# A change to a kernel

A Trainium2 kernel in raw Bass. Each change is traced through the code before it is run; then its result is given, and at the end why.

## The inputs

From the reference program:

~~~python
kernel_name = 'mk_conv_attn_hybrid_d2_conv_nhwc96_34fee0'
~~~

The reference program's inputs, by name, type and shape:

~~~text
x: float32 [8, 56, 56, 96]
L0_conv_ln1_w: float32 [96]
L0_conv_ln1_b: float32 [96]
L0_conv_in_proj_w: float32 [384, 96]
L0_conv_conv_w: float32 [192, 1, 3, 3]
L0_conv_conv_b: float32 [192]
L0_conv_x_proj_w: float32 [4, 38, 192]
L0_conv_dt_proj_w: float32 [4, 192, 6]
L0_conv_dt_proj_b: float32 [4, 192]
L0_conv_A_logs: float32 [768, 16]
L0_conv_Ds: float32 [768]
L0_conv_out_norm_w: float32 [192]
L0_conv_out_norm_b: float32 [192]
L0_conv_out_proj_w: float32 [96, 192]
L0_conv_ln2_w: float32 [96]
L0_conv_ln2_b: float32 [96]
L0_conv_fc1_w: float32 [384, 96]
L0_conv_fc1_b: float32 [384]
L0_conv_fc2_w: float32 [96, 384]
L0_conv_fc2_b: float32 [96]
L1_attn_Wqkv: float32 [96, 288]
L1_attn_bqkv: float32 [288]
L1_attn_Wff: float32 [96, 96]
L1_attn_bff: float32 [96]
L1_ffn_W1: float32 [384, 96]
L1_ffn_b1: float32 [384]
L1_ffn_W2: float32 [96, 384]
L1_ffn_b2: float32 [96]
~~~

## The kernel

This version passes the check below. Parts that the changes do not touch are left out, as marked.

~~~python
from contextlib import ExitStack
import concourse.bass as bass
from concourse import mybir
from concourse.bass import ds
F32 = mybir.dt.float32
BF16 = mybir.dt.bfloat16
F16 = mybir.dt.float16
E5M2 = mybir.dt.float8e5
ALU = mybir.AluOpType
ACT = mybir.ActivationFunctionType
AX_X = mybir.AxisListType.X
C = 96
D = 192
N = 16
K = 4
R = 6
H = W = 56
L = H * W
B = 8
PAIRS = B // 2
HID = 4 * C
TILES = 3
PE_TILES = (0, 2)
TOK = 112
BLK = L // TOK
CH = 4 * TOK
NCH = L // CH
RCH = 7 * W
NRCH = L // RCH
T = 2 * RCH
NT = L // T
STEPS = K * NT
UPS = TILES * N
UB = 4
AHEAD = 4
NB = N // UB
WP = W + 2
PIECES = 2 + TILES
REP = 3 * 2 * N
LOW = REP + 2 * R
LOG_MAX = 64.0
def build(nc, a, out):
    with ExitStack() as ctx:
        def sb(name, shape, dt=F32):
            return ctx.enter_context(nc.sbuf_tensor(name, shape, dt))
        def sem(name):
            return ctx.enter_context(nc.semaphore(name))
        ps = ctx.enter_context(nc.psum_tensor("ps", [128, 8, 512], F32))
        ident = sb("ident", [128, 128])
# ... lines 50 to 59 left out
        chan = sb("chan", [128, TILES, 16])
# ... lines 61 to 83 left out
        xconv = sb("xconv", [128, TILES, L])
        yscan = sb("yscan", [128, TILES, L])
        ARENA = 22850
        arena = sb("arena", [128, ARENA])
        def cut(at, parts, shape, dt=F32):
            n = 1
            for s in shape:
                n *= s
            words = n if dt == F32 else (n + 1) // 2 if dt in (BF16, F16) else (n + 3) // 4
            end = at + words
            assert end <= ARENA, (end, ARENA)
            v = arena[0:parts, at:end]
            if dt != F32:
                v = v.bitcast(dt)[:, 0:n]
            if len(shape) > 1:
                names = "abcd"[:len(shape)]
                v = v.rearrange(f"p ({' '.join(names)}) -> p {' '.join(names)}",
                                **{x: s for x, s in zip(names[1:], shape[1:])})
            return v, end
        xn, at = cut(0, C, [2 * L])
        xt_a = xconv[0:TOK].rearrange("q t l -> q (t l)")[:, 0:2 * BLK * C].rearrange("q (g c) -> q g c", c=C)
        sq_a, at = cut(at, TOK, [2 * BLK, C])
        xpad0, at = cut(at, 128, [H + 2, WP])
        xpad1, at = cut(at, 128, [H + 2, WP])
        xpad = [xpad0, xpad1]
        stat_a, at = cut(at, TOK, [4, 2 * BLK])
        stage_a, at = cut(at, TOK, [2, 4, C])
        dA, at = cut(0, 128, [2, T])
        dBx, at = cut(at, 128, [UB, T])
        hst, at = cut(at, 128, [UB, T])
        prod, at = cut(at, 128, [2, T])
        b_sb, at = cut(at, 128, [2, T])
        dt, at = cut(at, 128, [TILES, T])
        u, at = cut(at, 128, [TILES, T])
        sp_abs, at = cut(at, 128, [T])
        sp_exp, at = cut(at, 128, [T])
        sp_ln, at = cut(at, 128, [T])
        sp_relu, at = cut(at, 128, [T])
        lowrank, at = cut(at, LOW, [T])
        bc, at = cut(at, 96, [2, 2, T], BF16)
        sp_hi, at = cut(at, 96, [T], BF16)
        sp_r1, at = cut(at, 96, [T])
        sp_mid, at = cut(at, 96, [T], BF16)
        xT, at = cut(0, C + 1, [2, L])
        xt, at = cut(at, TOK, [2, BLK, C])
        sq_c0, at = cut(at, 128, [TILES, RCH])
# ... lines 130 to 132 left out
        gate, at = cut(at, 128, [TILES, CH])
        cen, at = cut(at, TOK, [8, C + 1])
        sqt, at = cut(at, TOK, [8, C])
        stat, at = cut(at, TOK, [4, 8])
        lnT, at = cut(at, C + 1, [2, CH])
        gated, _ = cut(at, 128, [TILES, CH])
        hid, at = cut(at, 128, [3, 2, CH])
        y16, at_q = cut(at, 128, [2 * 3, CH], F16)
        xq, at = cut(at_q, C, [2, CH], E5M2)
        hq, at = cut(at, 128, [2 * 3, CH], E5M2)
        o_st, at = cut(at, TOK, [8, C])
        gram_sb, at = cut(gate_at, C + 1, [2, C + 1])
        att1, at = cut(at, C + 1, [2, C])
        att2, at = cut(at, C, [2, C])
        att3 = att1[0:C]
        att_w, at = cut(at, C + 1, [2, C])
        o16, at = cut(at, TOK, [8, C], F16)
        xn_dram = nc.dram_tensor("xn_scratch", [C, 2 * L], F32, kind="Internal").ap()
# ... lines 151 to 155 left out
        ln1_step = sem("ln1_step")
# ... lines 157 to 165 left out
        padded = sem("padded")
        diag_ready = sem("diag_ready")
        conv_ready = sem("conv_ready")
        conv_step = sem("conv_step")
        silu_done = sem("silu_done")
# ... lines 171 to 242 left out
        def open_engine(eng):
            passed[eng.engine] = sem(f"passed_{len(passed)}")
        def apart(eng):
            eng.sem_inc(passed[eng.engine], 1)
        def end_phase(eng, p, i):
            apart(eng)
            eng.drain().then_inc(phase_done, 1)
            eng.wait_ge(phase_done, p * 15 + 5 * (i + 1))
            apart(eng)
        def slot(buf, par, *rest):
            if isinstance(par, int):
                return buf[(slice(None), par, *rest)]
            v = buf[(slice(None), ds(par, 1), *rest)]
            return v.rearrange("p a n -> p (a n)")
        def view(buf, t, k, c):
            at = c if k < 2 else NT - 1 - c
            if k % 2 == 0:
                return buf[:, t, ds(at * T, T)]
            return buf[:, t, :].rearrange("p (h w) -> p w h", w=W)[:, ds(at * (T // H), T // H), :]
        def timed(ap, k):
            if k < 2:
                return ap
            return ap[:, ::-1] if len(ap.shape) == 2 else ap[:, ::-1, ::-1]
        halves_of = (slice(0, 64), slice(64, 128))
        def wide(ap):
            return ap.rearrange("p (w h) -> p w h", h=H)
        def two(bank, n=RCH, parts=128):
            return ps[0:parts, bank:bank + 2, 0:n]
        def halves(ap):
            return ap.rearrange("p (a n) -> p a n", a=2)
        def tokens(bank):
            return ps[0:TOK, bank, 0:4 * C].rearrange("q (n c) -> q n c", n=4)
# ... lines 275 to 297 left out
            def load_tokens(p):
                for s in range(2):
                    sp.dma_start(xt_a[:, s * BLK:(s + 1) * BLK, :],
                                 tok_in[:, ds(p * 2 * BLK + s * BLK, BLK), :]).then_inc(x_loaded[s], 16)
# ... lines 302 to 327 left out
        def _(pool):
            open_engine(pool)
            def rstd(of, into, ready, done, value):
                pool.wait_ge(ready, value)
                apart(pool)
                pool.tensor_tensor(into, of, neg_half[:].to_broadcast([TOK, of.shape[1]]), ALU.pow).then_inc(done, 1)
            pool.wait_ge(rounded, ROUNDED)
            with pool.Fori(0, PAIRS) as p:
# ... lines 336 to 339 left out
                def scaled(k, c, t, group):
                    pool.wait_ge(dt_ready, group + 2)
                    apart(pool)
                    order = wide if k % 2 else (lambda v: v)
                    pool.tensor_tensor(order(timed(u[:, t, :], k)), order(timed(dt[:, t, :], k)),
                                       view(xconv, t, k, c), ALU.mult).then_inc(u_ready, 1)
                def units(base, t, b, prepare=None):
                    for j in range(UB):
                        n = base + b * UB + j
                        pool.wait_ge(b_copied, n + 2)
                        pool.wait_ge(h_ready, n + 1)
                        pool.tensor_tensor(dBx[:, j, :], u[:, t, :], b_sb[:, j % 2, :],
                                           ALU.mult).then_inc(dbx_ready, 1)
                        if prepare and j == 1:
                            prepare()
                def step_body(k, c, nxt):
                    step = p * STEPS + k * NT + c
                    def following():
                        if t < TILES - 1:
                            scaled(k, c, t + 1, step * TILES + t + 1)
                        elif nxt:
                            scaled(*nxt, 0, (step + 1) * TILES)
# ... lines 362 to 383 left out
        def _(act):
# ... lines 385 to 387 left out
            act.activation(negA[:], negA[:], ACT.Exp).then_inc(decay_exp, 1)
            with act.Fori(0, PAIRS) as p:
                for s in range(2):
                    here = slice(s * BLK, (s + 1) * BLK)
                    act.wait_ge(ln1_centred, p * 2 + s + 1)
                    act.activation(sq_a[:, here], xt_a[:, here], ACT.Square).then_inc(ln1_squared, 1)
                with act.Fori(0, NCH) as q:
                    for i in range(2):
                        act.wait_ge(ln1_turned, p * 2 * NCH + q * 2 + (i + 3))
                        apart(act)
                        act.activation(xn[:, ds(q * 2 * CH + i * CH, CH)], ps[0:C, i, 0:CH], ACT.Identity,
                                       bias=cvec[:, 1:2], scale=cvec[:, 0:1]).then_inc(xn_ready, 1)
                for tile in range(2):
                    t = PE_TILES[tile]
                    with act.Fori(0, NRCH // 2) as q:
                        for i in range(2):
                            act.wait_ge(conv_ready, (p * 2 + tile) * NRCH + q * 2 + (i + 1))
                            apart(act)
                            act.activation(xconv[:, t, ds(q * 2 * RCH + i * RCH, RCH)], ps[:, 4 + i, 0:RCH],
                                           ACT.Silu, bias=chan[:, t, 0:1]).then_inc(silu_done, 1)
                    if tile == 0:
                        act.wait_ge(conv_step, p * 9 + 9)
                        apart(act)
                        act.activation(xconv[:, 1], xconv[:, 1], ACT.Silu, bias=chan[:, 1, 0:1])
                end_phase(act, p, 0)
                act.preload_act_table_set("natural_log_exp_and_others")
                def softplus_act(j, k, t, step):
                    group = step * TILES + t
                    bias = dtb[:, k, t:t + 1]
                    if j == 0:
                        act.wait_ge(prep_ready, step * PIECES + t + 3)
                        act.wait_ge(dt_ready, group + 1)
                        act.activation(halves(sp_abs), two(prep_bank), ACT.Abs, bias=bias).then_inc(sp_act, 1)
                        act.activation(halves(sp_relu), two(prep_bank), ACT.Relu, bias=bias).then_inc(prep_free, 1)
                    if j == 1:
                        act.wait_ge(sp_act, group * 4 + 1)
                        act.activation(sp_exp, sp_abs, ACT.Exp, scale=-1.0).then_inc(sp_act, 1)
                    if j == 2:
                        act.wait_ge(sp_act, group * 4 + 2)
                        act.activation(sp_abs, sp_exp, ACT.Copy, bias=1.0).then_inc(sp_act, 1)
                        act.activation(sp_ln, sp_exp, ACT.Ln, bias=1.0).then_inc(sp_act, 1)
                def split_act_part(j, step, which):
                    n = step * 2 + which
                    if j == 0:
                        act.wait_ge(prep_ready, step * PIECES + which + 1)
                        act.wait_ge(split_dve, n * 2 + 1)
                        if which == 0:
                            act.activation(halves(lowrank), two(prep_bank, parts=LOW), ACT.Copy).then_inc(low_ready, 1)
                        act.activation(halves(sp_hi), two(prep_bank, parts=REP), ACT.Copy).then_inc(split_act, 1)
                    if j == UB - 1:
                        act.wait_ge(split_dve, n * 2 + 2)
                        act.activation(sp_mid, sp_r1, ACT.Copy).then_inc(split_act, 1)
                def units(base, k, t, b, prepare=None):
                    for j in range(UB):
                        n = base + b * UB + j
                        act.wait_ge(b_ready, n + 1)
                        act.wait_ge(dbx_ready, n + 1)
                        act.activation(halves(b_sb[:, j % 2, :]), two(b_bank), ACT.Copy).then_inc(b_copied, 1)
                        act.wait_ge(h_ready, n + UB - 1)
                        apart(act)
                        act.activation(dA[:, j % 2, :], dt[:, t, :], ACT.Exp,
                                       scale=negA[:, ds(b * UB + (k * UPS + t * N + j), 1)]).then_inc(dA_ready, 1)
                        if prepare:
                            prepare(j)
                def step_body(k, c, nxt):
                    step = p * STEPS + k * NT + c
                    def early(j):
                        if t == 0:
                            softplus_act(j - 1, k, 1, step)
                        elif nxt and t == 1:
                            split_act_part(j - 1 if j < UB - 1 else j, step + 1, 0)
                        elif nxt:
                            softplus_act(j - 1, nxt[0], 0, step + 1)
                    def late(j):
                        if t == 0:
                            softplus_act(j, k, 2, step)
                        elif nxt and t == 1:
                            split_act_part(j, step + 1, 1)
# ... lines 466 to 483 left out
                with act.Fori(0, NRCH // 2) as q:
# ... lines 485 to 496 left out
                    for i in range(2):
                        act.wait_ge(var_ready, it + (i + 1))
                        act.activation(sq_c[i][:, 0:2], ps[:, 4 * i + 2:4 * i + 4, 0:RCH], ACT.Ln,
                                       bias=eps_col[:, 0:1]).then_inc(ln_taken, 1)
                        for s in range(2):
                            act.activation(sq_c[i][halves_of[s], 2], ps[halves_of[s], 4 * i + 2 + s, 0:RCH], ACT.Ln,
                                           bias=eps_col[halves_of[s], 0:1]).then_inc(ln_taken, 1)
                    for i in range(2):
                        act.wait_ge(ln_taken, (it + (i + 1)) * 3 + 1)
                        act.activation(sq_c[i], sq_c[i], ACT.Exp, scale=-0.5).then_inc(rstd_ready, 1)
                    for i in range(2):
                        act.wait_ge(norm_scaled, it + (i + 3))
                        apart(act)
                        for t in range(TILES):
                            cols = yscan[:, t, ds(q * 2 * RCH + i * RCH, RCH)]
                            act.activation(cols, cols, ACT.Identity, bias=chan[:, t, 3:4],
                                           scale=chan[:, t, 2:3]).then_inc(norm_done, 1)
                def gate_act(it):
                    act.wait_ge(z_ready, it + 1)
                    act.activation(gate, ps[:, 0:3, 0:CH], ACT.Silu).then_inc(gate_ready, 1)
                def mlp_act(q, more):
                    it = p * NCH + q
                    for s in range(2):
                        act.wait_ge(ln2_turned, it * 2 + (s + 1))
                        act.activation(lnT[0:C, s], ps[0:C, 5 + s, 0:CH], ACT.Identity,
                                       bias=cvec[:, 3:4], scale=cvec[:, 2:3]).then_inc(ln2_affine, 1)
                    for s in range(2):
                        act.wait_ge(fc1_ready, it * 2 + (s + 1))
                        for m in range(3):
                            act.activation(hid[:, m, s], ps[:, m + 3 * s, 0:CH], ACT.Gelu_apprx_tanh,
                                           bias=b_f1[:, m:m + 1]).then_inc(gelu_ready, 1)
                    if more:
                        gate_act(it + 1)
# ... lines 530 to 539 left out
                def staged_act(q):
                    it = (p * NCH + q) * 2
                    for s in range(2):
                        act.wait_ge(att_out, it + (s + 1))
                        apart(act)
                        act.activation(lnT[:, s], xT[:, s, ds(q * CH, CH)], ACT.Copy).then_inc(att_staged, 1)
                def quantised_act(q):
                    it = (p * NCH + q) * 2
                    for s in range(2):
                        act.wait_ge(ffn_turned, it + (s + 1))
                        apart(act)
                        act.activation(xq[:, s], ps[0:C, 6 + s, 0:CH], ACT.Copy, saturate=False).then_inc(q_in, 1)
                def ffn_act(q, left):
                    it = (p * NCH + q) * 2
                    for s in range(2):
                        act.wait_ge(q_fc1, it + (s + 1))
                        act.activation(y16[:, 3 * s:3 * s + 3], ps[:, 3 * s:3 * s + 3, 0:CH], ACT.Copy).then_inc(q_fc1_half, 1)
                    if left > 1:
                        staged_act(q + 2)
                    if left:
                        quantised_act(q + 1)
                    for s in range(2):
                        act.wait_ge(q_fc2, it + (s + 1))
                        act.activation(o16[:, 4 * s:4 * s + 4], tokens(3 * s), ACT.Copy).then_inc(q_fc2_half, 1)
# ... lines 564 to 572 left out
        def _(dve):
            open_engine(dve)
            dve.wait_ge(loaded, 16 * len(loads))
            dve.tensor_scalar(negA[:], negA[:], LOG_MAX, None, ALU.min).then_inc(rounded, 1)
            dve.tensor_copy(q_w1[:], staged_w1, saturate=False).then_inc(rounded, 1)
            dve.tensor_copy(q_w2[:], staged_w2, saturate=False).then_inc(rounded, 1)
# ... lines 579 to 584 left out
            dve.memset(neg_half[:], -0.5).then_inc(rounded, 1)
            dve.tensor_reduce(chan[:, :, 1], dsk[:], AX_X, ALU.add).then_inc(rounded, 1)
            dve.wait_ge(rounded, 11)
            dve.tensor_copy(q_b1[:], q_b1r[:]).then_inc(rounded, 1)
            dve.tensor_copy(q_b2[:], q_b2r[:]).then_inc(rounded, 1)
            dve.wait_ge(decay_exp, 1)
            dve.tensor_scalar(negA[:], negA[:], -1.0, None, ALU.mult).then_inc(rounded, 1)
            for counter, ahead in credits:
                dve.sem_inc(counter, ahead)
            with dve.Fori(0, PAIRS) as p:
                images = [slice(s * BLK, (s + 1) * BLK) for s in range(2)]
                step = p * LN1_STEPS
                for s, here in enumerate(images):
                    xx, mean = xt_a[:, here, :], stat_a[:, 0, here]
                    dve.wait_ge(x_loaded[s], p * 16 + 16)
                    dve.tensor_reduce(mean, xx, AX_X, ALU.add).then_inc(ln1_step, 1)
                    dve.wait_ge(ln1_step, step + 2 * s + 1)
                    dve.tensor_scalar(mean, mean, 1.0 / C, None, ALU.mult).then_inc(ln1_step, 1)
                    dve.wait_ge(ln1_step, step + 2 * s + 2)
                    dve.tensor_tensor(xx, xx, mean.unsqueeze(2).to_broadcast([TOK, BLK, C]),
                                      ALU.subtract).then_inc(ln1_centred, 1)
                for t in PE_TILES:
                    for tap in range(9):
                        dve.tensor_scalar(yscan[:, t, tap * 128:(tap + 1) * 128], ident[:],
                                          chan[:, t, 4 + tap:5 + tap], None, ALU.mult).then_inc(diag_ready, 1)
                for s, here in enumerate(images):
                    var = stat_a[:, 1, here]
                    dve.wait_ge(ln1_squared, p * 2 + s + 1)
                    dve.tensor_reduce(var, sq_a[:, here], AX_X, ALU.add).then_inc(ln1_step, 1)
                    dve.wait_ge(ln1_step, step + s + 5)
                    dve.tensor_scalar(var, var, 1.0 / C, 1e-5, ALU.mult, ALU.add).then_inc(ln1_var, 1)
                for n, v in enumerate(xpad):
                    dve.memset(v[:, 0:H + 2:H + 1, :], 0.0).then_inc(ln1_step, 1)
                    dve.wait_ge(ln1_step, step + n + 7)
                    dve.memset(v[:, :, 0:WP:W + 1], 0.0)
                dve.wait_ge(ln1_rstd, p * 2 + 2)
                apart(dve)
                with dve.Fori(0, NCH) as q:
                    for i in range(2):
                        dve.wait_ge(ln1_turned, p * 2 * NCH + q * 2 + (i + 1))
                        dve.tensor_tensor(stage_a[:, i], xt_a[:, ds(q * 8 + i * 4, 4), :],
                                          stat_a[:, 2, ds(q * 8 + i * 4, 4)].unsqueeze(2).to_broadcast([TOK, 4, C]),
                                          ALU.mult).then_inc(ln1_scaled, 1)
                for t in range(TILES):
                    if t == 2:
                        out1 = xconv[:, 1, :].rearrange("p (h w) -> p h w", w=W)
                        dve.wait_ge(padded, (p * TILES + 2) * NRCH + 2)
                        apart(dve)
                        for tap in range(9):
                            dy, dx = divmod(tap, 3)
                            src, weight = xpad1[:, dy:dy + H, dx:dx + W], chan[:, 1, 4 + tap:5 + tap]
                            if tap == 0:
                                dve.tensor_scalar(out1, src, weight, None, ALU.mult).then_inc(conv_step, 1)
                            else:
                                dve.wait_ge(conv_step, p * 9 + tap)
                                dve.scalar_tensor_tensor(out1, src, weight, out1, ALU.mult, ALU.add).then_inc(conv_step, 1)
                        dve.wait_ge(conv_ready, p * 2 * NRCH + NRCH)
                        apart(dve)
                    with dve.Fori(0, NRCH // 2) as q:
                        for i in range(2):
                            dve.wait_ge(inproj_ready, (p * TILES + t) * NRCH + q * 2 + i + 1)
                            apart(dve)
                            dve.tensor_copy(xpad[t % 2][:, ds(q * 14 + i * 7 + 1, 7), 1:1 + W],
                                            ps[:, 2 + i, 0:RCH].rearrange("p (h w) -> p h w", w=W)).then_inc(padded, 1)
                end_phase(dve, p, 0)
                def softplus_dve(j, t, step):
                    group = step * TILES + t
                    if j == 2:
                        dve.wait_ge(sp_act, group * 4 + 4)
                        dve.scalar_tensor_tensor(sp_abs, sp_abs, -1.0, sp_exp, ALU.add, ALU.subtract).then_inc(sp_dve, 1)
                        dve.tensor_tensor(sp_relu, sp_ln, sp_relu, ALU.add).then_inc(sp_dve, 1)
                    if j == 3:
                        dve.wait_ge(sp_dve, group * 2 + 2)
                        dve.tensor_tensor(dt[:, t, :], sp_relu, sp_abs, ALU.subtract).then_inc(dt_ready, 1)
                def split_dve_part(j, par, step, which):
                    n = step * 2 + which
                    if j == 0:
                        dve.wait_ge(split_act, n * 2 + 1)
                        dve.scalar_tensor_tensor(halves(sp_r1), halves(sp_hi), split_mask[:, 0:1],
                                                 two(prep_bank, parts=REP), ALU.mult, ALU.add).then_inc(split_dve, 1)
                    if j == 3:
                        dve.wait_ge(split_act, n * 2 + 2)
                        dve.scalar_tensor_tensor(slot(bc, par, which), sp_mid, split_mask[:, 1:2], sp_r1,
                                                 ALU.mult, ALU.add).then_inc(split_dve, 1)
                def scan(n, j, col):
                    dve.wait_ge(dA_ready, n + 1)
                    dve.wait_ge(dbx_ready, n + 3)
                    dve.wait_ge(prod_ready, n + 1)
                    dve.tensor_tensor_scan(hst[:, j, :], dA[:, j % 2, :], dBx[:, j, :],
                                           carry[:, ds(col, 1)], ALU.mult, ALU.add).then_inc(h_ready, 1)
                def times_c(n, j, col, kept):
                    dve.wait_ge(h_ready, n + 1 + UB)
                    apart(dve)
                    dve.tensor_copy(carry[:, ds(col, 1)], hst[:, j, T - 1:T] if kept else zero_col[:])
                    dve.wait_ge(c_ready, n + 1)
                    dve.wait_ge(prod_used, n + 1)
                    dve.tensor_tensor(halves(prod[:, j % 2, :]), halves(hst[:, j, :]), two(c_bank),
                                      ALU.mult).then_inc(prod_ready, 1)
                def add_y(k, c, t, n):
                    dve.wait_ge(prod_used, n + 2)
# ... lines 685 to 692 left out
                    if k == 0:
                        dve.scalar_tensor_tensor(dst, halves(view(xconv, t, k, c)), chan[:, t, 1:2], src,
                                                 ALU.mult, ALU.add).then_inc(y_added, 1)
                    else:
                        dve.tensor_tensor(dst, dst, src, ALU.add).then_inc(y_added, 1)
                def units(base, col, b, kept, prepare=None):
                    for j in range(UB):
                        if not (isinstance(b, int) and b == 0 and j < 2):
                            scan(base + b * UB + j, j, b * UB + (col + j))
                            times_c(base + b * UB + (j - 1), (j - 1) % UB, b * UB + (col + j - 1), kept)
                        if prepare:
                            prepare(j)
                def step_body(k, c, nxt):
                    step = p * STEPS + k * NT + c
                    def early(j):
                        if t == 0:
                            softplus_dve(j, 1, step)
                        elif nxt and t == 1:
                            split_dve_part(j - 1 if j < UB - 1 else j, (c + 1) % 2, step + 1, 0)
                        elif nxt:
                            softplus_dve(j, 0, step + 1)
                    def late(j):
                        if t == 0:
                            softplus_dve(j, 2, step)
                        elif nxt and t == 1:
                            split_dve_part(j, (c + 1) % 2, step + 1, 1)
# ... lines 719 to 768 left out
                def ln_tokens(steps, done, src, ready, n, gram=None):
                    def four(buf, s):
                        return buf[:, 4 * s:4 * s + 4]
                    def wide_stat(row, s):
                        return four(stat[:, row, :], s).unsqueeze(2).to_broadcast([TOK, 4, C])
# ... lines 774 to 796 left out
                    for s in range(2):
                        dve.wait_ge(ln_rstd, n * 2 + (s + 1))
                        dve.tensor_tensor(four(body, s), four(body, s), wide_stat(2, s), ALU.mult).then_inc(ready, 1)
                dve.memset(xT[C:C + 1, :, :], 1.0).then_inc(ones_set, 1)
                dve.memset(cen[:, :, C:C + 1], 1.0).then_inc(ones_set, 1)
                dve.wait_ge(ones_set, p * 2 + 2)
                dve.wait_ge(c_loaded, p * 32 + 32)
                dve.wait_ge(norm_done, (p * NRCH + NRCH) * TILES)
                apart(dve)
                def gated_dve(q):
                    it = p * NCH + q
                    dve.wait_ge(gate_ready, it + 1)
                    dve.tensor_tensor(gated, gate, yscan[:, :, ds(q * CH, CH)], ALU.mult).then_inc(gated_ready, 1)
                def mlp_dve(q, more):
                    it = p * NCH + q
                    done = it * LN_STEPS
                    def res(s):
                        return xt[:, s, ds(q * 4, 4), :]
                    for s in range(2):
                        dve.wait_ge(outproj_ready, it * 2 + (s + 1))
                        dve.tensor_tensor(res(s), res(s), tokens(3 + s), ALU.add).then_inc(ln_step, 1)
                    ln_tokens(ln_step, done + 2, res, ln2_ready, p * 3 * NCH + q * 2, it * 2)
                    for s in range(2):
                        dve.wait_ge(fc2_ready, it * 2 + (s + 1))
                        dve.tensor_tensor(res(s), res(s), tokens((6, 3)[s]), ALU.add).then_inc(ln_step, 1)
                    for s in range(2):
                        dve.wait_ge(ln_step, done + (s + 13))
                        dve.tensor_tensor(res(s), res(s), b_f2[:].unsqueeze(1).to_broadcast([TOK, 4, C]),
                                          ALU.add).then_inc(ln_step, 1)
                    ln_tokens(ln_step, done + 16, res, tok_ready, p * 3 * NCH + q * 2 + 1)
                    if more:
# ... lines 828 to 832 left out
                def pair_of(bank, parts, n=C, pitch=C):
                    return ps[0:parts, bank, 0:2 * pitch].rearrange("p (s n) -> p s n", s=2)[:, :, 0:n]
# ... lines 835 to 839 left out
                dve.tensor_tensor(att2, pair_of(1, C), hmask[:].unsqueeze(1).to_broadcast([C, 2, C]),
                                  ALU.mult).then_inc(att_dve, 1)
                dve.wait_ge(att_pe, p * 4 + 3)
                dve.tensor_copy(att3, pair_of(2, C)).then_inc(att_dve, 1)
                dve.wait_ge(att_pe, p * 4 + 4)
                dve.tensor_tensor(att_w, pair_of(3, C + 1), b_ff[:].unsqueeze(1).to_broadcast([C + 1, 2, C]),
                                  ALU.add).then_inc(att_dve, 1)
                def attended_dve(q):
                    it = p * NCH + q
                    def res(s):
                        return xt[:, s, ds(q * 4, 4), :]
                    for s in range(2):
                        dve.wait_ge(att_out, it * 2 + (s + 3))
                        dve.tensor_tensor(res(s), res(s), tokens(6 + s), ALU.add).then_inc(att_step, 1)
                    ln_tokens(att_step, it * ATT_STEPS + 2, res, ffn_ready, p * 3 * NCH + 2 * NCH + q)
                def hidden_dve(q):
                    it = p * NCH + q
                    for s in range(2):
                        dve.wait_ge(q_fc1_half, it * 2 + (s + 1))
                        for m in range(3):
                            dve.tensor_scalar(y16[:, m + 3 * s], y16[:, m + 3 * s], q_b1[:, m:m + 1], None,
                                              ALU.add).then_inc(hidden_step, 1)
                    for s in range(2):
                        dve.wait_ge(hidden_step, it * 6 + (3 * s + 3))
                        apart(dve)
                        dve.tensor_scalar(hq[:, 3 * s:3 * s + 3], y16[:, 3 * s:3 * s + 3], 0.0, None, ALU.max,
                                          saturate=False).then_inc(q_hidden, 1)
                def result_dve(q):
                    it = p * NCH + q
                    for s in range(2):
                        here = o16[:, 4 * s:4 * s + 4]
                        dve.wait_ge(q_fc2_half, it * 2 + (s + 3))
                        dve.tensor_tensor(here, here, q_b2[:].unsqueeze(1).to_broadcast([TOK, 4, C]),
                                          ALU.add).then_inc(result_step, 1)
                    dve.wait_ge(stored, it * 32 + 1)
                    for s in range(2):
                        dve.wait_ge(result_step, it * 2 + (1 + s))
                        dve.tensor_tensor(o_st[:, 4 * s:4 * s + 4], xt[:, s, ds(q * 4, 4), :], o16[:, 4 * s:4 * s + 4],
                                          ALU.add).then_inc(result_ready, 1)
                attended_dve(0)
                attended_dve(1)
# ... lines 881 to 890 left out
        def _(pe):
            open_engine(pe)
            pe.wait_ge(loaded, 16 * len(loads))
            pe.wait_ge(rounded, ROUNDED)
            with pe.Fori(0, PAIRS) as p:
                with pe.Fori(0, NCH) as q:
                    for i in range(2):
                        pe.wait_ge(ln1_scaled, p * 2 * NCH + q * 2 + (i + 1))
                        pe.wait_ge(xn_ready, p * 2 * NCH + q * 2 + (i + 1))
                        for j in range(4):
                            mm = pe.transpose(ps[0:C, i, j * TOK:(j + 1) * TOK], stage_a[:, i, j, :],
                                              ident[0:TOK, 0:TOK])
                        mm.then_inc(ln1_turned, 1)
                pe.wait_ge(xn_ready, p * 2 * NCH + 2 * NCH + 2)
                pe.wait_ge(diag_ready, p * 18 + 18)
                apart(pe)
                def in_proj(t):
                    with pe.Fori(0, NRCH // 2) as q:
                        for i in range(2):
                            pe.wait_ge(padded, (p * TILES + t) * NRCH + q * 2 + (i + 1))
                            col = q * 2 * RCH + i * RCH
                            dst = ps[:, 2 + i, 0:RCH]
                            if t < 2:
                                mm = pe.matmul(dst, w_in[:, 0:128], xn[:, ds(col + t * L, RCH)], start=True, stop=True)
                            else:
                                pe.matmul(dst, w_x2[:, 0, :], xn[:, ds(col, RCH)], start=True, stop=False)
                                mm = pe.matmul(dst, w_x2[:, 1, :], xn[:, ds(col + L, RCH)], start=False, stop=True)
                            mm.then_inc(inproj_ready, 1)
                for tile, t in enumerate(PE_TILES):
                    in_proj(t)
                    if t == 0:
                        in_proj(1)
                    pe.wait_ge(padded, (p * TILES + t) * NRCH + NRCH + 2)
                    apart(pe)
                    with pe.Fori(0, NRCH // 2) as q:
                        for i in range(2):
                            pe.wait_ge(silu_done, (p * 2 + tile) * NRCH + q * 2 + (i + 1))
                            for tap in range(9):
                                dy, dx = divmod(tap, 3)
                                mm = pe.matmul(ps[:, 4 + i, 0:RCH].rearrange("p (h w) -> p h w", w=W),
                                               yscan[:, t, tap * 128:(tap + 1) * 128],
                                               xpad[t % 2][:, ds(q * 14 + (i * 7 + dy), 7), dx:dx + W],
                                               start=(tap == 0), stop=(tap == 8))
                            mm.then_inc(conv_ready, 1)
                end_phase(pe, p, 0)
                def xproj(h, k, c, step, which):
                    if h == 0:
                        if which == 0:
                            pe.wait_ge(prep_free, step * TILES + 1)
                        else:
                            pe.wait_ge(split_dve, step * 4 + 2)
                    lo, n = (0, LOW) if which == 0 else (LOW, REP)
                    dst = timed(ps[0:n, prep_bank + (h if k < 2 else 1 - h), 0:RCH], k)
                    for t in range(TILES):
                        mm = pe.matmul(dst, w_xp[:, k, t, lo:lo + n], half_view(k, c, t, h),
                                       start=(t == 0), stop=(t == TILES - 1))
                    if h == 1:
                        mm.then_inc(prep_ready, 1)
                def half_view(k, c, t, h):
                    v = view(xconv, t, k, c)
                    return v[:, h * (T // H // 2):(h + 1) * (T // H // 2), :] if k % 2 else v[:, h * RCH:(h + 1) * RCH]
                def dtproj(h, k, t, step):
                    if h == 0:
                        if t == 0:
                            pe.wait_ge(split_dve, step * 4 + 4)
                        else:
                            pe.wait_ge(prep_free, step * TILES + t + 1)
                        pe.wait_ge(low_ready, step + 1)
                    mm = pe.matmul(ps[:, prep_bank + h, 0:RCH], w_dt[:, k, t, :],
                                   lowrank[:, h * RCH:(h + 1) * RCH], start=True, stop=True)
                    if h == 1:
                        mm.then_inc(prep_ready, 1)
                def spread(n, idx, par, which):
                    bank, done, free = ((b_bank, b_ready, b_copied), (c_bank, c_ready, prod_ready))[which]
                    pe.wait_ge(free, n + (1 if which == 0 else UB))
                    if isinstance(idx, int):
                        pick = sel[:, idx % UPS, :]
                    else:
                        pick = sel[:, ds(idx, 1), :].rearrange("p a c -> p (a c)")
                    for h in range(2):
                        mm = pe.matmul(ps[:, bank + h, 0:RCH], pick,
                                       slot(bc, par, which, slice(h * RCH, (h + 1) * RCH)), start=True, stop=True)
                    mm.then_inc(done, 1)
                def total(n, i):
                    pe.wait_ge(prod_ready, n + 1 + UB)
                    for h in range(2):
                        mm = pe.matmul(ps[:, y_bank + h, 0:RCH], ident[:], prod[:, i, h * RCH:(h + 1) * RCH],
                                       start=False, stop=False, skip_group_check=True)
                    mm.then_inc(prod_used, 1)
                def units(step, base, t, b, par, next_par, prepare=None):
                    for j in range(UB):
                        n = base + b * UB + j
# ... lines 983 to 1001 left out
                    def early(j):
                        h = j - 2
                        if h >= 0 and t == 0:
                            dtproj(h, k, 2, step)
                        elif h >= 0 and nxt and t == 1:
                            xproj(h, *nxt, step + 1, 1)
                    def late(h):
                        if nxt and h < 2:
                            if t == 0:
                                xproj(h, *nxt, step + 1, 0)
                            else:
                                dtproj(h, nxt[0], t - 1, step + 1)
# ... lines 1014 to 1033 left out
                end_phase(pe, p, 1)
                def average(bank, src, done):
                    for s in range(2):
                        pe.matmul(ps[:, bank + s, 0:RCH], avg[:, 0, :], src(s), start=True, stop=False)
                        mm = pe.matmul(ps[:, bank + s, 0:RCH], avg[:, 1 + s, :], src(2), start=False, stop=True)
                    mm.then_inc(done, 1)
# ... lines 1040 to 1048 left out
                def turn(s, bank, done):
                    for n in range(4):
                        mm = pe.transpose(ps[0:C, bank, n * TOK:(n + 1) * TOK], cen[:, 4 * s + n, 0:C], ident[0:TOK, 0:TOK])
                    mm.then_inc(done, 1)
                def to_tokens(bank, operands, done):
                    for j in range(4):
                        ops = operands(slice(j * TOK, (j + 1) * TOK))
                        for i, (lhs, rhs) in enumerate(ops):
                            mm = pe.matmul(ps[0:TOK, bank, j * C:(j + 1) * C], lhs, rhs,
                                           start=(i == 0), stop=(i == len(ops) - 1))
                    mm.then_inc(done, 1)
                pe.wait_ge(c_loaded, p * 32 + 32)
                pe.wait_ge(ln_taken, (p * NRCH + NRCH) * 3 + 1)
                pe.matmul(ps[0:C + 1, 7, 0:256], zerob[:, 0:C + 1], zerob[:, 0:256], start=True, stop=True)
                def z_pe(q):
                    for t in range(2):
                        pe.matmul(ps[:, t, 0:CH], w_in[:, D:D + 128], xT[0:C, t, ds(q * CH, CH)], start=True, stop=True)
                    for s in range(2):
                        mm = pe.matmul(ps[:, 2, 0:CH], w_z2[:, s, :], xT[0:C, s, ds(q * CH, CH)],
                                       start=(s == 0), stop=(s == 1))
                    mm.then_inc(z_ready, 1)
# ... lines 1070 to 1113 left out
                def attended_pe(q):
                    it = p * NCH + q
                    for s in range(2):
                        pe.wait_ge(att_staged, it * 2 + (s + 1))
                        pe.wait_ge(q_in, it * 2 + (s + 1))
                        to_tokens(6 + s, lambda cols: [(lnT[:, s, cols], att_w[:, s, :])], att_out)
                def turned_pe(q):
                    it = p * NCH + q
                    for s in range(2):
                        pe.wait_ge(ffn_ready, it * 2 + (s + 1))
                        turn(s, 6 + s, ffn_turned)
                def ffn_pe(q, more):
                    it = p * NCH + q
                    if more:
                        attended_pe(q + 1)
                    for s in range(2):
                        pe.wait_ge(q_in, it * 2 + (s + 3))
                        pe.wait_ge(q_fc2_half, it * 2 + (s + 1))
                        apart(pe)
                        for m in range(3):
                            mm = pe.matmul(ps[:, m + 3 * s, 0:CH], q_w1[:, m * 128:(m + 1) * 128],
                                           xq[:, s, :], start=True, stop=True)
                        mm.then_inc(q_fc1, 1)
                    if more:
                        turned_pe(q + 1)
                    for s in range(2):
                        pe.wait_ge(q_hidden, it * 2 + (s + 1))
                        apart(pe)
                        to_tokens(3 * s, lambda cols: [(hq[:, m + 3 * s, cols], q_w2[:, m, :]) for m in range(3)], q_fc2)
                attended_pe(0)
                turned_pe(0)
                with pe.Fori(0, NCH - 1) as q:
                    ffn_pe(q, True)
                ffn_pe(NCH - 1, False)
                end_phase(pe, p, 2)
ROUNDED = 14
LN1_STEPS = 8
LN_STEPS = 2 * (1 + 5 + 2 + 5)
ATT_STEPS = 2 * (1 + 5)
def laid_out(x, **w):
    import numpy as np
    g = {k[3:]: np.asarray(v) for k, v in w.items()}
    g = {k.split("_", 1)[1] if k.split("_", 1)[0] in ("conv", "attn", "ffn") else k: v for k, v in g.items()}
    f = np.float32
    def tiles(v):
        return np.stack([v[:128], v[:128], np.concatenate([v[128:], v[128:]])], axis=1)
    def zeros(*s):
        return np.zeros(s, f)
    o = {"x": np.asarray(x)}
# ... lines 1163 to 1199 left out
    chan = zeros(128, TILES, 16)
# ... lines 1201 to 1232 left out
def kernel(**inputs):
    import concourse.bacc as bacc
    from concourse.bass_utils import run_bass_kernel_spmd
    arrays = laid_out(**inputs)
    nc = bacc.Bacc("TRN2", target_bir_lowering=False, num_devices=1)
    aps = {k: nc.dram_tensor(f"in_{k}", v.shape, mybir.dt.from_np(v.dtype), kind="ExternalInput").ap()
           for k, v in arrays.items()}
    out = nc.dram_tensor("out_x", (B, H, W, C), F32, kind="ExternalOutput").ap()
    build(nc, aps, out)
    r = run_bass_kernel_spmd(nc, [{f"in_{k}": v for k, v in arrays.items()}], core_ids=[0])
    return r.results[0]["out_x"]
~~~

## The check

Each version is built for the chip and then run in the instruction-level simulator with its race detector on. The run must end, and the outputs must be finite and agree with the reference within bounds. A version can fail by a data race, a semaphore race, a deadlock, NaN or inf, wrong values, a read of memory that it has not written, or a refusal by the build. The simulator fills memory that was never written with NaN and refuses most reads of bytes that still belong to an earlier tile.

## Change 1, to the kernel above

~~~diff
--- before.py
+++ after.py
@@ -20,7 +20,6 @@
 PAIRS = B // 2
 HID = 4 * C
 TILES = 3
-PE_TILES = (0, 2)
 TOK = 112
 BLK = L // TOK
 CH = 4 * TOK
@@ -103,9 +102,10 @@
         xn, at = cut(0, C, [2 * L])
         xt_a = xconv[0:TOK].rearrange("q t l -> q (t l)")[:, 0:2 * BLK * C].rearrange("q (g c) -> q g c", c=C)
         sq_a, at = cut(at, TOK, [2 * BLK, C])
-        xpad0, at = cut(at, 128, [H + 2, WP])
-        xpad1, at = cut(at, 128, [H + 2, WP])
-        xpad = [xpad0, xpad1]
+        xpad = []
+        for t in range(TILES):
+            v, at = cut(at, 128, [H + 2, WP])
+            xpad.append(v)
         stat_a, at = cut(at, TOK, [4, 2 * BLK])
         stage_a, at = cut(at, TOK, [2, 4, C])
         dA, at = cut(0, 128, [2, T])
@@ -397,18 +397,16 @@
                         apart(act)
                         act.activation(xn[:, ds(q * 2 * CH + i * CH, CH)], ps[0:C, i, 0:CH], ACT.Identity,
                                        bias=cvec[:, 1:2], scale=cvec[:, 0:1]).then_inc(xn_ready, 1)
-                for tile in range(2):
-                    t = PE_TILES[tile]
-                    with act.Fori(0, NRCH // 2) as q:
-                        for i in range(2):
-                            act.wait_ge(conv_ready, (p * 2 + tile) * NRCH + q * 2 + (i + 1))
-                            apart(act)
-                            act.activation(xconv[:, t, ds(q * 2 * RCH + i * RCH, RCH)], ps[:, 4 + i, 0:RCH],
-                                           ACT.Silu, bias=chan[:, t, 0:1]).then_inc(silu_done, 1)
-                    if tile == 0:
-                        act.wait_ge(conv_step, p * 9 + 9)
+                with act.Fori(0, NRCH // 2) as q:
+                    for i in range(2):
+                        act.wait_ge(conv_ready, p * NRCH + q * 2 + (i + 1))
                         apart(act)
-                        act.activation(xconv[:, 1], xconv[:, 1], ACT.Silu, bias=chan[:, 1, 0:1])
+                        act.activation(xconv[:, 0, ds(q * 2 * RCH + i * RCH, RCH)], ps[:, 4 + i, 0:RCH],
+                                       ACT.Silu, bias=chan[:, 0, 0:1]).then_inc(silu_done, 1)
+                for t in range(1, TILES):
+                    act.wait_ge(conv_step, (p * 2 + t) * 9)
+                    apart(act)
+                    act.activation(xconv[:, t], xconv[:, t], ACT.Silu, bias=chan[:, t, 0:1])
                 end_phase(act, p, 0)
                 act.preload_act_table_set("natural_log_exp_and_others")
                 def softplus_act(j, k, t, step):
@@ -603,10 +601,9 @@
                     dve.wait_ge(ln1_step, step + 2 * s + 2)
                     dve.tensor_tensor(xx, xx, mean.unsqueeze(2).to_broadcast([TOK, BLK, C]),
                                       ALU.subtract).then_inc(ln1_centred, 1)
-                for t in PE_TILES:
-                    for tap in range(9):
-                        dve.tensor_scalar(yscan[:, t, tap * 128:(tap + 1) * 128], ident[:],
-                                          chan[:, t, 4 + tap:5 + tap], None, ALU.mult).then_inc(diag_ready, 1)
+                for tap in range(9):
+                    dve.tensor_scalar(yscan[:, 0, tap * 128:(tap + 1) * 128], ident[:],
+                                      chan[:, 0, 4 + tap:5 + tap], None, ALU.mult).then_inc(diag_ready, 1)
                 for s, here in enumerate(images):
                     var = stat_a[:, 1, here]
                     dve.wait_ge(ln1_squared, p * 2 + s + 1)
@@ -626,26 +623,24 @@
                                           stat_a[:, 2, ds(q * 8 + i * 4, 4)].unsqueeze(2).to_broadcast([TOK, 4, C]),
                                           ALU.mult).then_inc(ln1_scaled, 1)
                 for t in range(TILES):
-                    if t == 2:
-                        out1 = xconv[:, 1, :].rearrange("p (h w) -> p h w", w=W)
-                        dve.wait_ge(padded, (p * TILES + 2) * NRCH + 2)
-                        apart(dve)
-                        for tap in range(9):
-                            dy, dx = divmod(tap, 3)
-                            src, weight = xpad1[:, dy:dy + H, dx:dx + W], chan[:, 1, 4 + tap:5 + tap]
-                            if tap == 0:
-                                dve.tensor_scalar(out1, src, weight, None, ALU.mult).then_inc(conv_step, 1)
-                            else:
-                                dve.wait_ge(conv_step, p * 9 + tap)
-                                dve.scalar_tensor_tensor(out1, src, weight, out1, ALU.mult, ALU.add).then_inc(conv_step, 1)
-                        dve.wait_ge(conv_ready, p * 2 * NRCH + NRCH)
-                        apart(dve)
                     with dve.Fori(0, NRCH // 2) as q:
                         for i in range(2):
                             dve.wait_ge(inproj_ready, (p * TILES + t) * NRCH + q * 2 + i + 1)
                             apart(dve)
-                            dve.tensor_copy(xpad[t % 2][:, ds(q * 14 + i * 7 + 1, 7), 1:1 + W],
+                            dve.tensor_copy(xpad[t][:, ds(q * 14 + i * 7 + 1, 7), 1:1 + W],
                                             ps[:, 2 + i, 0:RCH].rearrange("p (h w) -> p h w", w=W)).then_inc(padded, 1)
+                dve.wait_ge(padded, (p * TILES + TILES) * NRCH + 2)
+                apart(dve)
+                for t in range(1, TILES):
+                    conv = xconv[:, t, :].rearrange("p (h w) -> p h w", w=W)
+                    for tap in range(9):
+                        dy, dx = divmod(tap, 3)
+                        src, weight = xpad[t][:, dy:dy + H, dx:dx + W], chan[:, t, 4 + tap:5 + tap]
+                        if tap == 0:
+                            dve.tensor_scalar(conv, src, weight, None, ALU.mult).then_inc(conv_step, 1)
+                        else:
+                            dve.wait_ge(conv_step, (p * 2 + (t - 1)) * 9 + tap)
+                            dve.scalar_tensor_tensor(conv, src, weight, conv, ALU.mult, ALU.add).then_inc(conv_step, 1)
                 end_phase(dve, p, 0)
                 def softplus_dve(j, t, step):
                     group = step * TILES + t
@@ -902,7 +897,7 @@
                                               ident[0:TOK, 0:TOK])
                         mm.then_inc(ln1_turned, 1)
                 pe.wait_ge(xn_ready, p * 2 * NCH + 2 * NCH + 2)
-                pe.wait_ge(diag_ready, p * 18 + 18)
+                pe.wait_ge(diag_ready, p * 9 + 9)
                 apart(pe)
                 def in_proj(t):
                     with pe.Fori(0, NRCH // 2) as q:
@@ -916,22 +911,19 @@
                                 pe.matmul(dst, w_x2[:, 0, :], xn[:, ds(col, RCH)], start=True, stop=False)
                                 mm = pe.matmul(dst, w_x2[:, 1, :], xn[:, ds(col + L, RCH)], start=False, stop=True)
                             mm.then_inc(inproj_ready, 1)
-                for tile, t in enumerate(PE_TILES):
+                for t in range(TILES):
                     in_proj(t)
-                    if t == 0:
-                        in_proj(1)
-                    pe.wait_ge(padded, (p * TILES + t) * NRCH + NRCH + 2)
-                    apart(pe)
-                    with pe.Fori(0, NRCH // 2) as q:
-                        for i in range(2):
-                            pe.wait_ge(silu_done, (p * 2 + tile) * NRCH + q * 2 + (i + 1))
-                            for tap in range(9):
-                                dy, dx = divmod(tap, 3)
-                                mm = pe.matmul(ps[:, 4 + i, 0:RCH].rearrange("p (h w) -> p h w", w=W),
-                                               yscan[:, t, tap * 128:(tap + 1) * 128],
-                                               xpad[t % 2][:, ds(q * 14 + (i * 7 + dy), 7), dx:dx + W],
-                                               start=(tap == 0), stop=(tap == 8))
-                            mm.then_inc(conv_ready, 1)
+                with pe.Fori(0, NRCH // 2) as q:
+                    for i in range(2):
+                        pe.wait_ge(silu_done, p * NRCH + q * 2 + (i + 1))
+                        pe.wait_ge(padded, (p * TILES + 1) * NRCH + 2)
+                        for tap in range(9):
+                            dy, dx = divmod(tap, 3)
+                            mm = pe.matmul(ps[:, 4 + i, 0:RCH].rearrange("p (h w) -> p h w", w=W),
+                                           yscan[:, 0, tap * 128:(tap + 1) * 128],
+                                           xpad[0][:, ds(q * 14 + (i * 7 + dy), 7), dx:dx + W],
+                                           start=(tap == 0), stop=(tap == 8))
+                        mm.then_inc(conv_ready, 1)
                 end_phase(pe, p, 0)
                 def xproj(h, k, c, step, which):
                     if h == 0:
@@ -1147,7 +1139,7 @@
                 ffn_pe(NCH - 1, False)
                 end_phase(pe, p, 2)
 ROUNDED = 14
-LN1_STEPS = 8
+LN1_STEPS = 6 + TILES
 LN_STEPS = 2 * (1 + 5 + 2 + 5)
 ATT_STEPS = 2 * (1 + 5)
 def laid_out(x, **w):
~~~

### Trace

1. Hunks in order.
   - `PE_TILES` is removed.
   - `xpad` becomes three arena cuts, so `stat_a` and `stage_a` move up.
   - ACT: the `conv_ready`/`silu_done` loop runs for tile 0 only (PSUM banks 4 and 5). Tiles 1 and 2 get an in-place Silu of `xconv[:, t]` after `conv_step`.
   - DVE: diagonals are made for tile 0 only, giving 9 `diag_ready`. Padding copies go to `xpad[t]`. A nine-tap loop for t = 1, 2 writes `xconv[:, t]` and increments `conv_step`.
   - PE: `diag_ready` target 9 per pair, three `in_proj` calls, then one convolution over `xpad[0]`.
   - `LN1_STEPS = 6 + TILES`.

2. Space, in fp32 words per partition.
   - `xn` is 2·3136 = 6272. `sq_a` is 56·96 = 5376, reaching 11648.
   - Each xpad is 58·58 = 3364, so the three end at 15012, 18376 and 21740.
   - `stat_a` 224 reaches 21964; `stage_a` 2·4·96 = 768 reaches 22732.
   - ARENA is 22850, which leaves 118 words (472 bytes). The assertion in `cut` holds. The later layouts restart with `cut(0, ...)`, so the shift does not reach them.

3. Do the new addresses hit something live from another phase? Old phase 0 ended at 18376 + 224 + 768 = 19368; now words 19368 to 22732 are used too.
   - Compute engines are separated by `end_phase`, which drains and waits for all five increments, `p * 15 + 5 * (i + 1)`.
   - A DMA is different: `o_st` of pair p is read by output stores. If `gate_at` is 11648, the cuts put `o_st` at 11648 + 1344 + 776 + 768 + 32 + 896 + 2688 + 1344 + 224 + 672 = 20392, inside the new `xpad[2]`. A slightly later `gate_at` puts it on `xpad[2]`, `stat_a` or `stage_a`.
   - The DVE line `dve.wait_ge(stored, it * 32 + 1)` guards only the next `o_st` write. Whether SP waits for `stored` before its own phase end is in left-out lines, so this stays an unseen point and cannot be called a fault.

4. `ln1_step` counts. Per pair there are two mean reductions and two scalings (4), two variance reductions (6), then three border memsets (9).
   - `LN1_STEPS` is 9. The waits `step + n + 7` are 7, 8, 9 for n = 0, 1, 2, each the count right after that memset.
   - For p = 3, step = 27 and the last wait is 36 = 4·9. The counts agree.
   - The top and bottom rows land before the column memset overwrites the corners, for the new third buffer too.

5. Padding copies and PSUM banks 2 and 3. NRCH = 3136/392 = 8, so there are 24 pieces per pair.
   - PE waits `padded` ≥ (3p+t)·8 + 2q + i + 1. The first wait of 1 comes before any copy, so it needs the credit. The `+ 2` in `(p * TILES + TILES) * NRCH + 2` matches a credit of two; the `credits` list itself is left out.
   - Under that credit, piece 9 (t = 1, q = 0, i = 1) waits 10, meaning eight copies done, so piece 7 has left bank 3. The last piece, 23, waits 24, meaning 22 copies, so piece 21 has left bank 3.
   - DVE waits `inproj_ready` 1 through 24. The three consecutive `in_proj` calls keep the same order as before. No cycle arises, because DVE copies all 24 before it starts any tap.

6. Could a copy overwrite an `xpad` still being read? Formerly tile 2 reused buffer 0, and `dve.wait_ge(conv_ready, p * 2 * NRCH + NRCH)` covered that. It goes away together with the reuse: tile 2 now writes `xpad[2]`, which PE does not read. The next pair's memsets follow the phase barriers. The removed wait is not missed.

7. PE convolution: does it read finished rows? It waits `padded` ≥ (3p+1)·8 + 2, which is exactly all eight tile 0 copies of this pair.
   - The border writes precede those copies on DVE, and the Trainium skill states that VectorE's queue is strict FIFO and that a held start or pipeline drain is not a visibility fence.
   - The second memset has no increment of its own, but DVE afterwards waits `ln1_rstd` and the PE-dependent `inproj_ready`, and the `padded` increments fire on completion of later DVE instructions. The border columns are thus followed by many completed instructions on that queue.
   - `xpad[2]`'s final column memset is likewise followed by all stage multiplies and 24 copies.

8. Convolution pieces on banks 4 and 5.
   - PE waits `silu_done` 8p + 2q + i + 1 and ACT waits `conv_ready` 8p + 2q + i + 1.
   - First pair: PE pieces 0 and 1 proceed on the credit; piece 2 waits 3, one real Silu, so bank 4 is free. Last piece 7 waits 8, six Silus, so piece 5 has left bank 5.
   - At p = 1, ACT starts at 9 after eight increments. Both sides now advance eight per pair; the printed uses agree.
   - Each chain starts with `start=(tap == 0)` in its own bank, as the accumulation rule demands.

9. Diagonals: nine increments per pair, wait 9p + 9. Only `yscan[:, 0]` is used as stationary data, and only it is written. The wait covers every tap.

10. DVE taps. Before them comes `padded` ≥ (3p+3)·8 + 2: all 24 own copies complete, so reads of `xpad[1]` and `xpad[2]` do not rest on mere issue order.
    - At p = 0, t = 1, tap 1 waits 1 and tap 8 waits 8. At t = 2, tap 0 writes a fresh tile, tap 1 waits 9 + 1 = 10, tap 8 waits 17. At p = 3, t = 2, tap 8 waits 71 of a final 72.
    - Each read of `conv` sees the completed prior tap. The operands are all fp32 SBUF from partition 0, so the quadrant warning for two SBUF inputs does not apply. `conv` as input and output is the identical pattern.

11. ACT for t = 1 waits (2p+1)·9 and for t = 2 waits (2p+2)·9: 9 and 18, then 63 and 72 at p = 3. These are the last-tap counts.
    - ACT rewriting `xconv[:, 1]` while DVE writes `xconv[:, 2]` touches disjoint bytes.
    - Tile 2's bias and weights sit in `chan[:, 2, ...]`, the columns that previously fed its diagonal and Silu.

12. Does writing `xconv` destroy live tokens? `xt_a` covers 5376 words: tile 0 and the first 2240 of tile 1. PE starts `in_proj` only after every `xn_ready`, which follows all `ln1_turned` and so all `ln1_scaled` reads. Tile 0's Silu and the DVE taps come after that. No token read remains.

13. Weighing. Counts, banks, data order and space all close. The riskiest new access is `xpad[2]`: its fill is closed by the 24-copy `padded` wait, and its arithmetic by the per-tap `conv_step` waits. The remaining doubt is its arena overlap with `o_st` while an output store may be in flight, which would be a data race if SP does not wait. The printed lines do not show that fault, so the forecast is a pass.

Verdict before the run: it passes the check (chance of passing: 82 in 100).

### Result

The version passed the check.

## Why change 1 passed

A near version failed with a data race:

~~~text
RaceCondition: Single-core race (core 0)
READ(arena) without proper synchronization with prior op WRITE(arena) which is DVE instruction #3133, but this READ is only synchronized with DVE instructions through #3132.
Prior Instruction I-6857 : DVE TensorReduce wait:S[x_loaded0]>=R[DVE_tmp_6854] out=[dt.float32@arena_set+21740:[[22850, 112], [1, 28]]] in=[dt.float32@xconv_set:[[9408, 112], [96, 28], [1, 96]]] op=AluOpType.add axis=AxisListType.X  update:S[ln1_step]++1
[cut]
~~~

From that version to this one:

~~~diff
--- before.py
+++ after.py
@@ -1140,5 +1140,5 @@
                 end_phase(pe, p, 2)
 ROUNDED = 14
-LN1_STEPS = 8
+LN1_STEPS = 6 + TILES
 LN_STEPS = 2 * (1 + 5 + 2 + 5)
 ATT_STEPS = 2 * (1 + 5)
~~~

The place most easily broken is the pair base of `ln1_step`. Each pair now increments it nine times: two mean reductions, two scalings, two variance reductions and three border memsets, since `for n, v in enumerate(xpad):` has a third buffer. `step = p * LN1_STEPS` must advance equally, and `LN1_STEPS = 6 + TILES` gives 9.

With `LN1_STEPS = 8`, the first pair is exact. At p = 1 the counter stands at 9 and step is 8, so `dve.wait_ge(ln1_step, step + 2 * s + 1)` asks for 9, which is already met. It no longer proves that this pair's reduction has finished.

The message names that reduction: I-6857, a TensorReduce waiting on `x_loaded0` and writing arena offset 21740, which is `stat_a` row 0, 28 columns. The READ's instruction is cut; it is likely the following `dve.tensor_scalar(mean, mean, 1.0 / C, None, ALU.mult)`, in pair p = 1.

The deciding rule comes from the message, and the Trainium skill's VectorE page agrees: same-engine read-after-write on VectorE, with no explicit drain between, needs a semaphore, because the automatic pipeline drain does not make it safe. That page supports likely harm on trn2; this version on a chip was not run.

The trace in hindsight. The forecast was right. Step 4 decided it: nine increments per pair against `LN1_STEPS` of 9, ending at 36 = 4·9.

Step 7 is false in "a held start or pipeline drain is not a visibility fence": the skill page says this only of the drain; a held instruction "starts only when every earlier Vector instruction has finished".

Step 3 supposed `gate_at` to be 11648 and left SP's `stored` wait open; both rest on left-out lines. The pass shows that the simulator's race detector found no such race; it settles nothing about the chip. Steps 5, 7, 8, 10 and 12 rest on credits whose list is left out. The remaining counts recompute as written.

To carry over. When a change adds an increment inside a loop over buffers, recount the increments per outer trip and compare them with the constant that sets the base of every wait; a base too small shows only from the second trip on.
